# A change to a kernel

A Trainium2 kernel in Tile. Each change is traced through the code before it is run; then its result is given, and at the end why.

## The inputs

From the reference program:

~~~python
kernel_name = 'mk_adj_preln_d4_adj_256_8db07b'
~~~

The reference program's inputs, by name, type and shape:

~~~text
x: float32 [128, 64, 256]
adj: float32 [64, 64]
L0_gnn_Wg0: float32 [256, 256]
L0_gnn_bg0: float32 [256]
L0_gnn_Wg1: float32 [256, 256]
L0_gnn_bg1: float32 [256]
L0_gnn_Wih: float32 [4, 1024, 256]
L0_gnn_Whh: float32 [4, 1024, 256]
L0_gnn_bih: float32 [4, 1024]
L0_gnn_bhh: float32 [4, 1024]
L1_gnn_W_lin: float32 [256, 256]
L1_gnn_W_val: float32 [256, 256]
L1_gnn_a: float32 [4, 64]
L1_gnn_W_out: float32 [256, 256]
L1_gnn_src: int32 [512]
L1_gnn_dst: int32 [512]
L2_gnn_W1: float32 [512, 256]
L2_gnn_b1: float32 [512]
L2_gnn_g1: float32 [512]
L2_gnn_be1: float32 [512]
L2_gnn_W2: float32 [256, 512]
L2_gnn_b2: float32 [256]
L2_gnn_g2: float32 [256]
L2_gnn_be2: float32 [256]
L3_gnn_W: float32 [256, 256]
L3_gnn_a: float32 [512, 1]
~~~

## The kernel

This version passes the check below. Parts that the changes do not touch are left out, as marked.

~~~python
from contextlib import ExitStack
from itertools import chain
import concourse.bass as bass
import concourse.tile as tile
from concourse import mybir
from concourse.masks import make_identity
from concourse._compat import with_exitstack
F32 = mybir.dt.float32
BF16 = mybir.dt.bfloat16
F32R = mybir.dt.float32r
I32 = mybir.dt.int32
AF = mybir.ActivationFunctionType
ALU = mybir.AluOpType
AX = mybir.AxisListType
P = 128
T = 64
D = 256
HEADS = 4
E = 512
NE = E // P
MAX_SKIP = 4
NEG = -1.0e30
CHUNK = 512
UNIT = 1024
GROUP = 2048
@with_exitstack
def gnn_stack_kernel(ctx: ExitStack, tc: tile.TileContext, a: dict, out: bass.AP):
    nc = tc.nc
    NTOK = out.shape[0]
    NCH = NTOK // CHUNK
    NGR = NTOK // GROUP
    const = ctx.enter_context(tc.tile_pool(name="const", bufs=1))
    dram = ctx.enter_context(tc.tile_pool(name="dram", bufs=1, space=bass.MemoryType.DRAM))
    stat = ctx.enter_context(tc.tile_pool(name="stat", bufs=4))
    hpool = ctx.enter_context(tc.tile_pool(name="hpool", bufs=2))
    psums = {"banks": None}
    def bank():
        return psums["now"].tile([P, 512], F32, tag="bank", name="bank", bufs=psums["banks"])
    def pair_bank():
# ... lines 40 to 45 stand in the diff
    def token_tiles(ap, n=0):
        return ap[n * CHUNK : (n + 1) * CHUNK, :].rearrange("(i p) d -> p i d", p=P)
    bdA = const.tile([P, P], F32, tag="bdA", name="bdA")
    adj2 = const.tile([P, T], F32, tag="adj2", name="adj2")
    adjT2 = const.tile([P, T], F32, tag="adjT2", name="adjT2")
    nc.vector.memset(bdA, 0.0)
    ident = const.tile([P, P], F32, tag="ident", name="ident")
    make_identity(nc, ident)
    eps = const.tile([P, 1], F32, tag="eps", name="eps")
    nc.vector.memset(eps, 1e-5)
    def late(ins):
        tc.keep_in_program_order(ins)
    half_power = const.tile([P, 4], F32, tag="half_power", name="half_power")
    nc.gpsimd.memset(half_power, -0.5)
    class Norm:
        def __init__(self, xt, root_on_scalar=False, keep=late):
            self.xt, self.root_on_scalar, self.keep, self.h = xt, root_on_scalar, keep, None
            self.st = stat.tile([P, 4, 6], F32, tag="ln_st", name="ln_st")
            self.mv = stat.tile([P, 4, 2], F32, tag="ln_mv", name="ln_mv")
        def stats(self, i):
            self.keep(nc.vector.bn_stats(self.st[:, i, :], self.xt[:, i, :]))
            self.keep(nc.vector.bn_aggr(self.mv[:, i, :], self.st[:, i, :]))
        def roots(self):
            mv = self.mv
            rs = self.rs = stat.tile([P, 4], F32, tag="ln_rs", name="ln_rs")
            nm = self.nm = stat.tile([P, 4], F32, tag="ln_nm", name="ln_nm")
            if self.root_on_scalar:
                nc.scalar.activation(rs, mv[:, :, 1], AF.Sqrt, bias=eps)
                nc.vector.reciprocal(rs, rs)
                nc.vector.scalar_tensor_tensor(nm, mv[:, :, 0], -1.0, rs, ALU.mult, ALU.mult)
            else:
                nc.gpsimd.tensor_scalar(rs, mv[:, :, 1], 1e-5, None, ALU.add)
                nc.gpsimd.tensor_tensor(rs, rs, half_power, ALU.pow)
                nc.gpsimd.tensor_tensor(nm, mv[:, :, 0], rs, ALU.mult)
                nc.gpsimd.tensor_scalar(nm, nm, -1.0, None, ALU.mult)
        def scaled(self, i):
            if self.h is None:
                self.h = hpool.tile([P, 4, D], F32, tag="h", name="h")
            self.keep(
                nc.scalar.activation(
                    self.h[:, i, :],
                    self.xt[:, i, :],
                    AF.Relu,
                    bias=self.nm[:, i : i + 1],
                    scale=self.rs[:, i : i + 1],
                )
            )
        def placed(self, i):
            if self.h is None:
                self.h = hpool.tile([P, 4, D], F32, tag="h", name="h")
            self.keep(
                nc.gpsimd.tensor_scalar(
                    self.h[:, i, :],
                    self.xt[:, i, :],
                    self.rs[:, i : i + 1],
                    self.nm[:, i : i + 1],
                    ALU.mult,
# ... lines 103 to 111 stand in the diff
            return self.h
    def quarter_sums(v, s):
        a11, a12, a21, a22 = v[:, 0, :, 0, :], v[:, 1, :, 0, :], v[:, 0, :, 1, :], v[:, 1, :, 1, :]
        for o, x, y, op in (
            (s[:, 0], a21, a22, ALU.add),
            (s[:, 1], s[:, 0], a11, ALU.subtract),
            (s[:, 2], a12, s[:, 1], ALU.subtract),
            (a21, a11, a21, ALU.subtract),
        ):
            nc.gpsimd.tensor_tensor(o, x, y, op)
        return {1: a11, 2: a12, 3: s[:, 2], 4: a22, 5: s[:, 0], 6: s[:, 1], 7: a21}
    def aggregate(h, bd, dst):
        for c in range(2):
            p = bank()
            for i in range(4):
                mm(p[:, i * P : (i + 1) * P], h[:, i, c * P : (c + 1) * P], bd)
            nc.vector.tensor_copy(dst[:, c, :], p)
    def transpose_features(h, dst, ip, keep=None):
        p = bank()
        for i2 in range(2):
            for c in range(2):
                k = (i2 * 2 + c) * P
                ins = nc.tensor.transpose(p[:, k : k + P], h[:, 2 * ip + i2, c * P : (c + 1) * P], ident)
                if keep and k == 0:
                    keep(ins)
        nc.scalar.activation(
            dst[:, :, ip * 256 : (ip + 1) * 256].rearrange("p c (i t) -> p i c t", i=2),
            p.rearrange("p (i c t) -> p i c t", i=2, c=2),
            AF.Relu,
        )
    def add_transposed(xt, i0, src, col):
        p = bank()
        for i2 in range(2):
            for c in range(2):
                k = (i2 * 2 + c) * P
                ins = nc.tensor.transpose(
                    p[:, k : k + P], src[:, c, col + i2 * P : col + (i2 + 1) * P], ident
# ... lines 149 to 164 left out
    def late_tables():
        with ExitStack() as setup:
            s2 = setup.enter_context(tc.tile_pool(name="s2", bufs=1, side="right"))
# ... lines 168 to 175 left out
            for h in range(2):
                r = slice(h * T, (h + 1) * T)
                nc.vector.tensor_copy(eye[r, :], ident[r, r])
# ... lines 179 to 182 left out
            nc.vector.tensor_tensor(anT, adjT2, eye, ALU.add)
            yield
            deg = s2.tile([P, 3], F32, tag="deg", name="deg")
            diag = s2.tile([P, T], F32, tag="diag", name="diag")
            nc.vector.tensor_tensor(diag, an, eye, ALU.mult)
            nc.vector.tensor_reduce(deg[:, 0:1], anT, AX.X, ALU.add)
            nc.vector.tensor_reduce(deg[:, 1:2], an, AX.X, ALU.add)
            nc.vector.tensor_reduce(deg[:, 2:3], diag, AX.X, ALU.add)
# ... lines 191 to 201 left out
            p = bank()
            mm(p[:, :T], dinv_b[:T, :], ident[:T, :T])
# ... lines 204 to 208 left out
            p = bank()
            for c in range(2):
                for k in range(2):
                    mm(
# ... lines 213 to 238 left out
    def edge_tables():
        with ExitStack() as setup:
            s1 = setup.enter_context(tc.tile_pool(name="s1", bufs=1, side="right"))
            def wide(tag, dtype=F32):
                return s1.tile([P, E], dtype, tag=tag, name=tag)
            acol = s1.tile([P, 2], F32, tag="acol", name="acol")
            nc.sync.dma_start(out=acol, in_=a["a1"])
            ahalf = s1.tile([P, 2], F32, tag="ahalf", name="ahalf")
            for h in range(HEADS):
                for c in range(2):
                    at = h % 2 * T + c * 32
                    nc.sync.dma_start(
                        out=ahalf[32 * h : 32 * h + 32, c : c + 1], in_=a["a1"][at : at + 32, h // 2 : h // 2 + 1]
                    )
            src_i = wide("wide0", I32)
            nc.sync.dma_start(out=src_i, in_=a["src"].partition_broadcast(P))
            ecol_i = s1.tile([P, 2, NE], I32, tag="ecol_i", name="ecol_i")
            for k, name in enumerate(("src", "dst")):
                nc.sync.dma_start(out=ecol_i[:, k, :], in_=a[f"{name}_col"])
            iota_i = wide("wide1", I32)
            iota = wide("iota")
            nc.gpsimd.iota(iota_i, pattern=[[1, E]], base=0, channel_multiplier=0)
            node_i = s1.tile([P, 1], I32, tag="node_i", name="node_i")
            for h in range(2):
                nc.gpsimd.iota(node_i[h * T : (h + 1) * T, :], pattern=[[1, 1]], base=0, channel_multiplier=1)
            index_i = s1.tile([P, NE], I32, tag="index_i", name="index_i")
            nc.gpsimd.iota(index_i, pattern=[[P, NE]], base=0, channel_multiplier=1)
            yield
            nc.vector.memset(afield, 0.0)
            nc.vector.memset(keep, 0.0)
            sign = s1.tile([P, 2], F32, tag="sign", name="sign")
            nc.vector.tensor_scalar(sign, ahalf, 0.0, 2.0, ALU.is_ge, ALU.mult)
            nc.vector.tensor_scalar(sign, sign, -1.0, None, ALU.add)
            nc.vector.tensor_tensor(fold, sign[:, 0:1], sign[:, 1:2], ALU.mult)
            for h in range(HEADS):
                r = slice(32 * h, 32 * h + 32)
                nc.vector.tensor_copy(afield[r, 32 + h : 33 + h], sign[r, 1:2])
            yield
            wlin = s1.tile([P, 2, D], F32, tag="wlin", name="wlin")
            nc.sync.dma_start(out=wlin, in_=a["W_linT"])
# ... lines 279 to 288 stand in the diff
            signed = s1.tile([P, 2, D], F32, tag="signed", name="signed")
            wq = s1.tile([P, 2, D + HEADS], F32, tag="wq", name="wq")
            nc.vector.tensor_tensor(signed, wlin, arow.unsqueeze(1).to_broadcast([P, 2, D]), ALU.mult)
            nc.vector.tensor_reduce(
                wq[:, :, D:], signed.rearrange("p k (h d) -> p k h d", h=HEADS), AX.X, ALU.add
            )
            yield
            nc.vector.tensor_scalar(wq[:, :, D:], wq[:, :, D:], 0.25, None, ALU.mult)
            nc.scalar.activation(arow, arow, AF.Abs)
            for k in range(2):
                nc.vector.tensor_tensor(
                    wq[:, k, :D].rearrange("p (c h j) -> p h c j", c=2, h=HEADS),
                    wlin[:, k, :].rearrange("p (h c j) -> p h c j", c=2, h=HEADS),
                    arow.rearrange("p (h c j) -> p h c j", c=2, h=HEADS),
                    ALU.mult,
                )
            nc.sync.dma_start(out=wq_mem, in_=wq)
            node = s1.tile([P, 1], F32, tag="node", name="node")
            nc.vector.tensor_copy(node, node_i)
            yield
            nc.vector.tensor_copy(iota, iota_i)
            key_b = wide("wide2")
            nc.vector.tensor_copy(key_b, src_i)
            yield
            nc.vector.scalar_tensor_tensor(key_b, key_b, float(E), iota, ALU.mult, ALU.add)
            ecol = s1.tile([P, 2, NE], F32, tag="ecol", name="ecol")
            nc.vector.tensor_copy(ecol, ecol_i)
            index = s1.tile([P, NE], F32, tag="index", name="index")
            nc.vector.tensor_copy(index, index_i)
            key = s1.tile([P, NE], F32, tag="key", name="key")
            nc.vector.scalar_tensor_tensor(key, ecol[:, 0, :], float(E), index, ALU.mult, ALU.add)
            yield
            for k in range(NF):
                nc.sync.dma_start(
                    out=fields1[k].rearrange("(p r) c -> p (r c)", p=P).rearrange("p (k c) -> p k c", c=256),
                    in_=keep[:, :256].unsqueeze(1).to_broadcast([P, FIELD * T // P // 256, 256]),
# ... lines 325 to 338 left out
            for k, end in enumerate((src, dst)):
# ... lines 340 to 342 left out
                p = bank()
                for ec in range(NE):
                    mm(p, spread[:, ec, :], moved[:, ec, :], ec == 0, ec == NE - 1)
# ... lines 346 to 351 left out
            p = bank()
            for ec in range(NE):
                nc.tensor.transpose(p[:, ec * P : (ec + 1) * P], both[:, ec * P : (ec + 1) * P], ident)
# ... lines 355 to 392 left out
            p = bank()
            mm(p[:T, :], adj2[:T, :], src[:T, :])
# ... lines 395 to 397 left out
            p = bank()
            mm(p, ones[:T, :], dst[:T, :])
# ... lines 400 to 404 left out
    w0 = l0out.enter_context(tc.tile_pool(name="w0", bufs=1, side="right"))
    with ExitStack() as l0:
# ... lines 407 to 431 left out
        bias = w0.tile([P, MAX_SKIP, 8], F32, tag="bias", name="bias")
        bias2 = w0.tile([P, MAX_SKIP, 8], F32, tag="bias2", name="bias2")
        ones = w0.tile([P, P], F32, tag="ones", name="ones")
        nc.vector.memset(ones, 1.0)
        weights = {}
        with ExitStack() as conv:
            psums["now"] = conv.enter_context(
                tc.tile_pool(name="psum0", bufs=8, space=bass.MemoryType.PSUM, reuse_waits="tile")
            )
            def cpool(name, bufs):
                return conv.enter_context(tc.tile_pool(name=name, bufs=bufs, reuse_waits="tile"))
            xin = cpool("xin", 4)
            g0 = cpool("g0", 5)
            wc = cpool("wc", 1)
            hop = cpool("hop", 3)
            def load_x(n):
                xt = xin.tile([P, 4, D], F32, tag="xin", name="xin")
                nc.sync.dma_start(out=xt, in_=token_tiles(a["x"], n))
                return xt
            coming = {0: xin.tile([P, 4, D], F32, tag="xin", name="xin")}
            first_x = token_tiles(a["x"], 0)
            for i in range(4):
                nc.sync.dma_start(out=coming[0][:, i, :], in_=first_x[:, i, :])
            for src_, dst_ in (("adjT", adjT2), ("adj", adj2)):
                for h in range(2):
                    nc.scalar.dma_start(out=dst_[h * T : (h + 1) * T, :], in_=a[src_])
            coming[1] = load_x(1)
            wg0 = wc.tile([P, 2, D], F32, tag="wg0", name="wg0")
            nc.sync.dma_start(out=wg0, in_=a["Wg0"])
            bg0 = wc.tile([P, 2], F32, tag="bg0", name="bg0")
            nc.scalar.dma_start(out=bg0, in_=a["bg0"])
            wg1 = wc.tile([P, 2, D], F32, tag="wg1", name="wg1")
            nc.sync.dma_start(out=wg1, in_=a["Wg1"])
            bg1 = wc.tile([P, D], F32, tag="bg1", name="bg1")
            nc.scalar.dma_start(out=bg1, in_=a["bg1"].partition_broadcast(P))
            for n in (2, 3):
                coming[n] = load_x(n)
            nc.sync.dma_start(out=bias, in_=a["bih"])
            nc.sync.dma_start(out=bias2, in_=a["bhh"])
# ... lines 471 to 483 stand in the diff
                aggT = g0.tile([P, 2, CHUNK], F32, tag="aggT", name="aggT")
                h1T = g0.tile([P, 2, CHUNK], F32, tag="h1T", name="h1T")
                aggregate(h, bdA, aggT)
                yield
                for c in range(2):
                    p = bank()
                    for k in range(2):
                        mm(p, wg0[:, k, c * P : (c + 1) * P], aggT[:, k, :], k == 0, k == 1)
                    nc.vector.scalar_tensor_tensor(
                        h1T[:, c, :].rearrange("p (b t) -> p b t", t=T),
                        rsum_b,
                        bg0[:, c : c + 1],
                        p.rearrange("p (b t) -> p b t", t=T),
                        ALU.mult,
                        ALU.add,
                    )
                    nc.scalar.activation(h1T[:, c, :], h1T[:, c, :], AF.Relu)
                yield
                z = aggT.rearrange("p c t -> p (c t)").rearrange("p (i d) -> p i d", i=4)
                for ip in range(2):
                    p = bank()
                    for i2 in range(2):
                        i = 2 * ip + i2
                        for k in range(2):
                            mm(
                                p[:, i2 * D : (i2 + 1) * D],
                                h1T[:, k, i * P : (i + 1) * P],
                                wg1[:, k, :],
                                k == 0,
                                k == 1,
                            )
                    nc.vector.tensor_tensor(
                        z[:, 2 * ip : 2 * ip + 2, :],
                        p.rearrange("p (i d) -> p i d", i=2),
                        bg1.unsqueeze(1).to_broadcast([P, 2, D]),
                        ALU.add,
                    )
                yield
                if n < NCH // 2:
                    col = n % 2 * CHUNK
                    dst = hTs0[n // 4][:, n % 4 // 2, :, col : col + CHUNK]
                else:
                    dst = hop.tile([P, 2, CHUNK], F32, tag="hop", name="hop")
                for c in range(2):
                    p = bank()
                    for i in range(4):
                        mm(p[:, i * P : (i + 1) * P], z[:, i, c * P : (c + 1) * P], bdA)
                    nc.scalar.activation(dst[:, c, :], p, AF.Relu)
                if n >= NCH // 2:
                    nc.sync.dma_start(out=hmem[n], in_=dst)
            tables = chain(edge_tables(), late_tables())
            under_way = []
# ... lines 536 to 542 stand in the diff
                        next(tables, None)
# ... lines 544 to 550 stand in the diff
            tc.tile_pool(name="psuml", bufs=1, space=bass.MemoryType.PSUM, reuse_waits="tile")
        )
        psums["now"], psums["banks"] = psl, 2
        def lpool(name, bufs):
            return l0.enter_context(tc.tile_pool(name=name, bufs=bufs, reuse_waits="tile"))
        NMAX = 16 * (T // 3)
        xop = lpool("xop", 2)
        hop = lpool("hop2", 2)
        cp = lpool("cp", 2)
        gp = lpool("gp", 8)
        xres = l0out.enter_context(
            tc.tile_pool(name="xres", bufs=4, side="right", reuse_waits="tile")
        )
        class Step:
            def __init__(self, phase, w, g, b0, nb, t, state):
                self.phase, self.w, self.g, self.b0, self.nb, self.t, self.state = phase, w, g, b0, nb, t, state
                self.nw = T // w
                self.N = nb * self.nw
                self.hq = hTs0[g % 2].rearrange("p u k t -> p (u k) t")
                self.gates = (0, 2, 1, 3) if t else (0, 2, 3)
                self.act = {}
            def nodes(self, blocks, s):
                c0 = self.b0 * T
                if self.w == 3:
                    v = self.hq[:, blocks, c0 : c0 + self.nb * T].rearrange("p q (b t) -> p q b t", t=T)
                    return v[:, :, :, s : s + 61 : 3]
                return self.hq[:, blocks, c0 + s : c0 + self.nb * T - self.w + s + 1 : self.w]
            def as_nodes(self, ap):
                return ap.rearrange("p q (b n) -> p q b n", n=self.nw) if self.w == 3 else ap
            def prepare(self, beside):
                N, t = self.N, self.t
                apart = beside is not None and beside.t == 0 and beside.w > 1
                if apart and self.w > 2 and t == 0:
                    apart = False
                x = xop.tile([P, 7 * NMAX], F32, tag="x", name="xop")
                if self.w == 1:
# ... lines 587 to 626 left out
            def new_gate(self, q):
                N = self.N
                if self.w == 1:
                    ts = [gp.tile([P, 4 * NMAX], F32, tag="gate", name="gate")[:, : 2 * N] for _ in range(2)]
# ... lines 631 to 639 left out
            def func(self, q, out, in_, j):
                nc.scalar.activation(
# ... lines 642 to 644 left out
                    bias=bias[:, self.w - 1, 2 * q + j : 2 * q + j + 1],
                )
            def gate(self, q):
                N = self.N
                pa = psl.tile([P, 512], F32, tag="pa", name="pa", bufs=3)
                pb = psl.tile([P, 512], F32, tag="bank", name="pb", bufs=2)
# ... lines 651 to 732 left out
        def group_out(g, c):
            for u in range(2):
                n = 4 * g + 2 * u + c
                xt = residual.pop(n)
                for ip in range(2):
                    add_transposed(xt, 2 * ip, hTs0[g % 2][:, u], c * CHUNK + ip * 256)
# ... lines 739 to 744 left out
        def first_norms1(norms):
            for step in range(8):
                if step < 4:
                    for i in range(2):
                        norms[step // 2].stats(step % 2 * 2 + i)
# ... lines 750 to 767 left out
        for slot in range(len(tasks) + 2):
            new = tasks[slot] if slot < len(tasks) else None
            if slot == len(tasks):
                for _ in norm_steps:
# ... lines 772 to 774 left out
                for ip in range(2):
                    transpose_features(norms1[0].h, first_hT, ip, late)
            if new:
                step = steps[new[0]]
                one = step.gate(new[1])
                next(one)
            if len(flight) > 1:
                old = flight.pop(0)
                next(old[1], None)
                next(flight[-1][1])
            elif flight and not new:
                old = flight.pop(0)
# ... lines 787 to 791 left out
            if new:
                next(one)
                flight.append((new, one))
                at, k = new[0], new[2]
                while outs and outs[0][0] <= slot:
                    group_out(*outs.pop(0)[1:])
# ... lines 798 to 804 left out
            while later and later[0][0] <= slot:
                _, kind, n = later.pop(0)
                residual[n] = fetch_x(n)
            next(norm_steps, None)
            while later_weights and later_weights[0][0] <= slot:
                _, ph = later_weights.pop(0)
                weights["ih", ph] = Weights("ih", phases[ph], late)
            if old:
                (at, q, k), step = old[0], steps[old[0][0]]
                if k == len(step.gates) - 1:
                    if at + 1 == len(steps) or steps[at + 1].phase != step.phase:
                        phase_over(step.phase)
                    if step.phase == len(phases) - 1 and step.t == 1 and step.g == NGR - 1:
# ... lines 818 to 820 left out
                        for n in range(2):
                            xt = flat[:, n, :].rearrange("p (i d) -> p i d", i=4)
                            nc.sync.dma_start(out=xt, in_=xa[n])
                            norms1[n] = Norm(xt)
# ... lines 825 to 827 left out
        last_outs = [(g, c) for _, g, c in outs]
    psums["banks"] = None
    with ExitStack() as l1:
# ... lines 831 to 861 left out
        hTs, queries, values, scores, waiting = {}, {}, {}, {}, []
        sums_of, values_bank = {}, [None]
        vec, w12t = {}, {}
        def layer2_weights():
            w12 = ctx.enter_context(tc.tile_pool(name="w12", bufs=1, side="right"))
            w1T = w12.tile([P, 2, 512], F32, tag="w1T", name="w1T")
            nc.sync.dma_start(out=w1T, in_=a["W1T"])
# ... lines 869 to 871 left out
            w1Q = quarter_sums(w1T.rearrange("p k (q j m) -> p k q j m", q=2, j=2), w1S)
# ... lines 873 to 877 left out
            w12t.update(w1T=w1T, w2T=w2T, w1Q=w1Q, x_rs=x_rs, x_nm=x_nm)
        def sums1(m, tiles):
            if m >= NCH:
                return
            if m not in norms1:
                norms1[m] = Norm(coming1.pop(m))
            for i in tiles:
                norms1[m].stats(i)
            if tiles[-1] == 3:
                norms1[m].roots()
        def turn1(m):
# ... lines 889 to 891 left out
            for ip in range(2):
                transpose_features(norms1[m].h, hTs[m], ip, late)
        def project(it):
# ... lines 895 to 898 left out
            p = bank()
            if not i % 2:
                values_bank[0] = bank()
# ... lines 902 to 923 left out
            if i == 3 and n < NCH - KEPT:
                nc.gpsimd.dma_start(out=xv_mem[n], in_=values.pop(n))
# ... lines 926 to 948 left out
        def score(q, lrs):
            g, i = q // 8, q % 8
            if i == 0:
                scores[g] = bank()
# ... lines 953 to 963 left out
        def linear_part(g):
            s = sums_of.pop(g)
# ... lines 966 to 972 left out
        def edge_softmax(g):
# ... lines 974 to 999 left out
            p = bank()
            for ec in range(NE):
                ins = nc.tensor.transpose(p[:, ec * P : (ec + 1) * P], e[:, ec * P : (ec + 1) * P], ident)
# ... lines 1003 to 1061 left out
        def fetch(n):
            if n in values:
                xv = values.pop(n)
# ... lines 1065 to 1094 left out
        def weigh(n):
            xv, att = fetched.pop(n), turned.pop(n)
# ... lines 1097 to 1118 left out
        def put_out(n, yT, halves=(0, 1)):
            xt = fetched_x[n]
            for b in halves:
                p = bank()
# ... lines 1123 to 1154 left out
        def step_behind():
            while behind:
# ... lines 1157 to 1159 left out
                except StopIteration:
                    behind.pop(0)
# ... lines 1162 to 1169 left out
        def values_of(n, hold=False):
            one = (n, *weigh(n))
            if n == 6:
                step_behind()
                put_out(*split.pop(), (1,))
# ... lines 1175 to 1183 left out
            if n == 5:
                split.extend(weighed)
                put_out(*weighed.pop(), (0,))
# ... lines 1187 to 1191 left out
            weighed.append(one)
            if not hold:
                for _ in range(2 if n > 6 else 4):
                    if unnormed:
                        sums(*unnormed.pop(0), 7 <= n < 11)
        def flush_stores():
            while stores:
                m, xt = stores.pop()
                nc.sync.dma_start(out=xb[m], in_=xt)
        def flush_values():
            if weighed:
                put_out(*weighed.pop())
        split = []
        def next_score():
            q, lrs = waiting.pop(0)
# ... lines 1207 to 1210 left out
        def edges(q):
# ... lines 1212 to 1226 left out
            if last_outs:
                group_out(*last_outs.pop(0))
# ... lines 1229 to 1248 left out
        for q in range(NT // 2):
# ... lines 1250 to 1256 left out
            for _ in range(4 if last_one else 0):
# ... lines 1258 to 1262 left out
        def scale_x(n, xt, keep=late):
            h2[n] = hpool.tile([P, 4, D], F32, tag="h", name="h")
            for i in range(4):
                keep(
                    nc.scalar.activation(
# ... lines 1268 to 1270 left out
                        bias=w12t["x_nm"][:, n, i : i + 1],
# ... lines 1272 to 1274 left out
        for n in range(4, NCH):
            if n == 4:
                for _ in range(7):
# ... lines 1278 to 1282 left out
            if n - 10 in first_x2:
                scale_x(n - 10, first_x2.pop(n - 10))
# ... lines 1285 to 1287 left out
        while unnormed:
            sums(*unnormed.pop(0))
    l01.close()
    w1T, w2T, w1Q, x_rs, x_nm = (w12t[k] for k in ("w1T", "w2T", "w1Q", "x_rs", "x_nm"))
    with ExitStack() as l2:
# ... lines 1293 to 1296 left out
        xin2 = pool2("xin2", 4)
        def load_x2(n):
            xt = xin2.tile([P, 4, D], F32, tag="xin2", name="xin2")
            nc.sync.dma_start(out=xt, in_=xb[n])
            return xt
        class Fold:
            def __init__(self, stats, parts, bias, gamma, beta, tag):
                self.stats, self.vecs = stats, (bias, gamma, beta)
                for name, width in (("mv", 2), ("scale", 1), ("shift", 1), ("mean", 1)):
                    shape = [P, parts, 2] if width == 2 else [P, parts]
                    setattr(self, name, w2p.tile(shape, F32, tag=name + tag, name=name + tag))
            def sums(self, r, keep):
                for m in range(r.start, r.stop):
                    keep(
                        nc.vector.bn_aggr(
                            self.mv[:, m, :], self.stats[:, m, :, :].rearrange("p n s -> p (n s)")
                        )
                    )
            def of(self, r, summed=False, keep=late):
                if not summed:
                    self.sums(r, keep)
                bias, gamma, beta = (v[:, r] for v in self.vecs)
                scale, mean, shift = self.scale[:, r], self.mean[:, r], self.shift[:, r]
                keep(nc.scalar.activation(scale, self.mv[:, r, 1], AF.Sqrt, bias=eps))
                keep(nc.vector.tensor_tensor(mean, self.mv[:, r, 0], bias, ALU.add))
                keep(nc.vector.tensor_tensor(mean, bias, mean, ALU.subtract))
# ... lines 1323 to 1332 left out
        hs = [
            [hsp.tile([P, 2, CHUNK], F32, tag="hs", name=f"h{n}_{k}") for k in range(2)]
            for n in range(NCH)
        ]
        with ExitStack() as dense2:
# ... lines 1338 to 1342 left out
            def product(parts, targets):
                first_one = True
                for i, (lhs, x, last_one) in enumerate(parts):
# ... lines 1346 to 1352 left out
                    targets = [(k, p, False) for k, p, _ in targets]
            def quarters(parts, dst, ready, split=False):
                pa = ps2.tile([P, 512], F32, tag="pa", name="pa", bufs=3)
                pb = ps2.tile([P, 512], F32, tag="bank", name="pb", bufs=2)
# ... lines 1357 to 1395 left out
            with ExitStack() as first_dense:
                sides1 = first_dense.enter_context(tc.tile_pool(name="sides1", bufs=2, reuse_waits="tile"))
                def aggregated(n):
# ... lines 1399 to 1405 left out
                    h = h2.pop(n)
                    for c in range(2):
                        p = bank()
                        for i in range(4):
                            mm(p[:, i * P : (i + 1) * P], h[:, i, c * P : (c + 1) * P], bdH)
# ... lines 1411 to 1424 left out
                scale_x(2, coming2.pop(2))
                aggregated(1)
                scale_x(3, coming2.pop(3))
# ... lines 1428 to 1431 left out
                for slot, (pr, m2) in enumerate(tasks):
# ... lines 1433 to 1435 left out
                    one = first_layer(pr, m2)
                    next(one)
                    if flight:
                        next(flight[-1])
                    if len(flight) > 1:
                        next(flight.pop(0), None)
                    if n + 3 < NCH:
                        coming2[n + 3] = load_x2(n + 3)
                    if n + 1 < NCH:
                        scale_x(n + 1, coming2.pop(n + 1))
                    if n < NCH:
                        aggregated(n)
                    next(one)
                    flight.append(one)
                def relu(pr, kb, us=(0, 1)):
                    for u in us:
                        for k in range(2):
                            m = 2 * kb + k
                            v = hs[2 * pr + u][kb][:, k, :]
                            nc.scalar.activation(
# ... lines 1456 to 1458 left out
                                bias=fold1.shift[:, m : m + 1],
                                scale=fold1.scale[:, m : m + 1],
                            )
                early = xin2.tile([P, 2, CHUNK], F32, tag="xin2", name="early")
# ... lines 1463 to 1471 left out
                next(flight.pop(0), None)
                relu(0, 0, (1,))
                begin(0)
                next(flight.pop(0), None)
# ... lines 1476 to 1518 left out
            for pr in range(2, NP):
# ... lines 1520 to 1523 left out
                one = second_layer(pr, False)
                next(one)
                next(flight[-1])
                next(flight.pop(0), None)
                next(one)
                flight.append(one)
            next(flight[-1])
            next(flight.pop(0), None)
            next(flight.pop(0), None)
# ... lines 1533 to 1552 left out
        def first_norm():
# ... lines 1554 to 1559 left out
            h = norms[0] = as_tokens(v)
            hT = t2.tile([P, 2, CHUNK], F32, tag="aggT2", name="hT3")
            hT3[0] = hT
            for ip in range(2):
                r = slice(ip * 256, (ip + 1) * 256)
                late(nc.vector.tensor_scalar(
                    o[:, 0, r], v[:, 0, r], scale2[:, 0:1], shift2[:, 0:1], ALU.mult, ALU.add
                ))
                late(nc.scalar.activation(
                    o[:, 1, r], v[:, 1, r], AF.Identity, bias=shift2[:, 1:2], scale=scale2[:, 1:2]
                ))
            def add(ip):
                p = bank()
                for i in range(2):
                    for c in range(2):
                        k = (2 * ip + i) * P
                        ins = nc.tensor.transpose(
                            p[:, (2 * i + c) * P : (2 * i + c + 1) * P], o[:, c, k : k + P], ident
                        )
                        if i + c == 0:
                            late(ins)
                flat = xt[:, 2 * ip : 2 * ip + 2, :].rearrange("p i d -> p (i d)")
                late(nc.vector.tensor_tensor(flat, p, flat, ALU.add))
            def sums(ip):
                i2 = slice(2 * ip, 2 * ip + 2)
                for i in (2 * ip, 2 * ip + 1):
                    late(nc.vector.bn_stats(st[:, i, :], xt[:, i, :]))
                    late(nc.vector.bn_aggr(mv[:, i, :], st[:, i, :]))
                late(nc.scalar.activation(rs[:, i2], mv[:, i2, 1], AF.Sqrt, bias=eps))
            def root(ip):
                i2 = slice(2 * ip, 2 * ip + 2)
                late(nc.vector.reciprocal(rs[:, i2], rs[:, i2]))
                late(nc.vector.scalar_tensor_tensor(
                    nm[:, i2], mv[:, i2, 0], -1.0, rs[:, i2], ALU.mult, ALU.mult
                ))
                for i in (2 * ip, 2 * ip + 1):
# ... lines 1596 to 1601 stand in the diff
            root(0)
            sums(1)
            root(1)
# ... lines 1605 to 1610 stand in the diff
                        ins = nc.tensor.transpose(
                            p[:, (2 * i + c) * P : (2 * i + c + 1) * P],
                            h[:, 2 * ip + i, c * P : (c + 1) * P],
                            ident,
                        )
                        if i + c == 0:
                            late(ins)
                late(nc.scalar.activation(
                    hT[:, :, ip * 256 : (ip + 1) * 256].rearrange("p c (i t) -> p i c t", i=2),
                    p.rearrange("p (i c t) -> p i c t", i=2, c=2),
                    AF.Relu,
                ))
                yield
        os3 = {}
        def scale_o(n):
            half = (0, 1) if n % 2 == 0 else (1, 0)
            o = os3[n] = xin2.tile([P, 2, CHUNK], F32, tag="xin2", name="o")
            v = hs[n][0]
            for c in range(2 if n else 0):
                late(nc.gpsimd.tensor_scalar(
                    o[:, c, :], v[:, half[c], :], scale2[:, c : c + 1], shift2[:, c : c + 1], ALU.mult, ALU.add
                ))
        def second_norm(n):
            xt, v = xts[n], hs[n][0]
            o = os3.pop(n)
            p = pair_bank()
            for i in range(4):
                for c in range(2):
                    k = (i % 2 * 2 + c) * P
                    ins = nc.tensor.transpose(p[:, i // 2, k : k + P], o[:, c, i * P : (i + 1) * P], ident)
                    if i + c == 0:
                        late(ins)
            flat = xt.rearrange("p i d -> p (i d)")
            keep = late
            late(nc.vector.tensor_tensor(flat, p.rearrange("p b d -> p (b d)"), flat, ALU.add))
            yield
# ... lines 1647 to 1654 left out
            if n < 3:
                keep(nc.scalar.activation(rs, mv[:, :, 1], AF.Sqrt, bias=eps))
# ... lines 1657 to 1664 left out
            for i in range(4):
# ... lines 1666 to 1669 left out
                else:
                    nc.scalar.activation(
                        h[:, i, :], xt[:, i, :], AF.Identity, bias=nm[:, i : i + 1], scale=rs[:, i : i + 1]
                    )
        def features(n):
            h = norms.pop(n)
            p = pair_bank()
            for i in range(4):
                for c in range(2):
                    k = i % 2 * 2 * P + c * P
                    ins = nc.tensor.transpose(p[:, i // 2, k : k + P], h[:, i, c * P : (c + 1) * P], ident)
# ... lines 1681 to 1689 left out
        def project3(n, tiles):
# ... lines 1691 to 1693 left out
            for i in tiles:
                p = bank()
                for k in range(2):
                    mm(
# ... lines 1698 to 1705 left out
        def spread(n):
            wh = att3[n][0]
            hT3.pop(n)
# ... lines 1709 to 1715 left out
        def dense_scores(n):
            wh, across = att3[n][0], spreads.pop(n)
            p = bank()
# ... lines 1719 to 1731 left out
            for i in range(4):
                nc.scalar.activation(
                    e[:, i, :], e[:, i, :], AF.Exp, bias=nmx[:, i : i + 1], accum_out=den[:, i : i + 1]
# ... lines 1735 to 1737 left out
        def turn(n):
            e = att3[n][1]
            p = bank()
            for i in range(4):
                ins = nc.tensor.transpose(p[:T, i * P : (i + 1) * P], e[:, i, :], ident)
                if not i:
                    late(ins)
            f = att3[n][1] = fields[n % 2]
            for h in range(2):
                r = slice(h * T, (h + 1) * T)
                late((nc.scalar.copy if h else nc.vector.tensor_copy)(
                    f[r, :, r], p[:T, :].rearrange("p (i j) -> p i j", i=4)[:, :, r]
                ))
        def dense_values(n):
            wh, f, den = att3.pop(n)
            xt = xts.pop(n)
            p = pair_bank()
            for i in range(4):
                ins = nc.tensor.matmul(
                    p[:, i // 2, i % 2 * D : (i % 2 + 1) * D], f[:, i, :], wh[:, i, :D], start=True, stop=True
                )
                if not i:
                    late(ins)
            for i in range(4):
                nc.vector.scalar_tensor_tensor(
                    xt[:, i, :],
                    p[:, i // 2, i % 2 * D : (i % 2 + 1) * D],
                    den[:, i : i + 1],
                    xt[:, i, :],
                    ALU.mult,
                    ALU.add,
                )
                if n == NCH - 1 and i % 2:
                    nc.sync.dma_start(
                        out=token_tiles(out, n)[:, i - 1 : i + 1, :], in_=xt[:, i - 1 : i + 1, :]
                    )
            if n < NCH - 1:
# ... lines 1775 to 1781 stand in the diff
        second = second_norm(1)
        next(second)
        next(second)
        for _ in start:
            pass
# ... lines 1787 to 1800 stand in the diff
        run(second_norm(3))
        scale_o(5)
        coming = second_norm(4)
        next(coming)
        for n in range(1, NCH + 2):
            if n + 5 < NCH:
                fetch(n + 5)
# ... lines 1808 to 1815 stand in the diff
                project3(n, (0, 1, 2, 3))
                spread(n)
# ... lines 1818 to 1823 stand in the diff
                coming = second_norm(n + 4)
                next(coming)
def _laid_out(i):
    import numpy as np
    def rows(w):
        return w.reshape(-1, 128, w.shape[-1]).transpose(1, 0, 2)
    def column(v):
        return v.reshape(-1, 128).T
    def gates(w):
        return w.transpose(0, 2, 1).reshape(4, 2, 128, 1024).transpose(2, 0, 1, 3)
    i = {k: np.asarray(v) for k, v in i.items()}
    l0, l1, l2, l3 = ({k[7:]: v for k, v in i.items() if k.startswith(f"L{n}_")} for n in range(4))
    laid = {
        "x": i["x"].reshape(-1, 256),
        "adj": i["adj"],
        "adjT": i["adj"].T,
        "Wg0": rows(l0["Wg0"]),
        "Wg1": rows(l0["Wg1"]),
        "bg0": column(l0["bg0"]),
        "bg1": l0["bg1"],
        "WihT": gates(l0["Wih"]),
        "WhhT": gates(l0["Whh"]),
        "bih": l0["bih"].reshape(4, 8, 128).transpose(2, 0, 1),
        "bhh": l0["bhh"].reshape(4, 8, 128).transpose(2, 0, 1),
        "W_linT": rows(l1["W_lin"].T),
        "W_valT": rows(l1["W_val"].T),
        "W_outT": rows(l1["W_out"].T),
        "a1": column(l1["a"]),
        "src": l1["src"],
        "dst": l1["dst"],
        "src_col": column(l1["src"]),
        "dst_col": column(l1["dst"]),
        "W1T": rows(l2["W1"].T),
        "W2T": rows(l2["W2"].T),
        "W3": rows(l3["W"]),
        "W3T": rows(l3["W"].T),
# ... lines 1860 to 1864 left out
def kernel(**inputs):
# ... lines 1866 to 1871 left out
    for name, v in laid.items():
        arrays[f"in_{name}"] = v
        args[name] = nc.dram_tensor(
            f"in_{name}", v.shape, mybir.dt.from_np(v.dtype), kind="ExternalInput"
        ).ap()
    shape = np.shape(inputs["x"])
    out = nc.dram_tensor("out_x", laid["x"].shape, F32, kind="ExternalOutput").ap()
# ... lines 1879 to 1881 left out
    return np.asarray(r.results[0]["out_x"]).reshape(shape)
~~~

## The check

Each version is built for the chip and then run in the instruction-level simulator with its race detector on. The run must end, and the outputs must be finite and agree with the reference within bounds. A version can fail by a data race, a semaphore race, a deadlock, NaN or inf, wrong values, a read of memory that it has not written, or a refusal by the build. The simulator fills memory that was never written with NaN and refuses most reads of bytes that still belong to an earlier tile. Tile gives a tile its slot at its first write; tiles of one tag take their slots in the order in which the code first writes them, while other ready work may be reordered; a deadlock over slots is found when the kernel is built.

## Change 1, to the kernel above

~~~diff
--- before.py
+++ after.py
@@ -40,6 +40,10 @@
         return psums["now"].tile([P, 2, 512], F32, tag="pair", name="pair", bufs=2)
     def mm(o, lhsT, rhs, start=True, stop=True):
         nc.tensor.matmul(o, lhsT, rhs, start=start, stop=stop)
+    def turn_over(lhsT, rhs, times):
+        p = bank()
+        for _ in range(times):
+            late(nc.tensor.matmul(p[:, : rhs.shape[-1]], lhsT, rhs, start=True, stop=True))
     xa = [dram.tile([P, 4, D], F32, tag=f"xa{n}", name=f"xa{n}") for n in range(NCH)]
     xv_mem = [dram.tile([P, 4, D], F32, tag=f"xv{n}", name=f"xv{n}") for n in range(NCH)]
     xb = [dram.tile([P, 4, D], F32, tag=f"xb{n}", name=f"xb{n}") for n in range(NCH)]
@@ -103,9 +107,7 @@
                     ALU.add,
                 )
             )
-        def all(self):
-            for i in range(4):
-                self.stats(i)
+        def finished(self):
             self.roots()
             for i in range(4):
                 self.scaled(i)
@@ -279,10 +281,11 @@
             diag = s1.tile([P, 2, P], F32, tag="diag_a", name="diag_a")
             for c in range(2):
                 nc.vector.tensor_scalar(diag[:, c, :], ident, acol[:, c : c + 1], None, ALU.mult)
-            yield
+            for _ in range(4):
+                yield
             p = bank()
             for c in range(2):
-                mm(p[:, c * P : (c + 1) * P], ones, diag[:, c, :])
+                late(nc.tensor.matmul(p[:, c * P : (c + 1) * P], ones, diag[:, c, :], start=True, stop=True))
             arow = s1.tile([P, D], F32, tag="arow", name="arow")
             nc.scalar.copy(arow, p[:, :D])
             yield
@@ -471,13 +474,20 @@
             for h in range(2):
                 r = slice(h * T, (h + 1) * T)
                 nc.gpsimd.tensor_copy(bdA[r, r], adjT2[r, :])
+            turn_over(ones, ones, 4)
             rsum = wc.tile([P, T], F32, tag="rsum", name="rsum")
             p = bank()
-            mm(p[:, :T], ones[:T, :], adjT2[:T, :])
+            late(nc.tensor.matmul(p[:, :T], ones[:T, :], adjT2[:T, :], start=True, stop=True))
+            turn_over(ones, ones, 8)
             nc.vector.tensor_copy(rsum, p[:, :T])
             rsum_b = rsum.unsqueeze(1).to_broadcast([P, 8, T])
             def graph_convolutions(n):
-                h = Norm(coming.pop(n), True).all()
+                norm = Norm(coming.pop(n), True)
+                for i in range(4):
+                    norm.stats(i)
+                    if n == 1 and i == 1:
+                        yield
+                h = norm.finished()
                 if 4 <= n + 3 < NCH:
                     coming[n + 3] = load_x(n + 3)
                 yield
@@ -536,7 +546,10 @@
             for n in range(NCH + 4):
                 if n < NCH:
                     under_way.append(graph_convolutions(n))
-                for one in under_way[-1:] + under_way[:-1] if n < NCH else list(under_way):
+                turns = under_way[-1:] + under_way[:-1] if n < NCH else list(under_way)
+                if n == 1:
+                    turns += under_way[-1:]
+                for one in turns:
                     if next(one, 0) == 0:
                         under_way.remove(one)
                     if n >= 3:
@@ -544,7 +557,7 @@
                 if n == 2:
                     weights["ih", 0], weights["ih", 1] = Weights("ih", 1), Weights("ih", 2)
                     weights["hh", 1] = Weights("hh", 2)
-                    nc.vector.tensor_tensor(bias, bias, bias2, ALU.add)
+                    late(nc.vector.tensor_tensor(bias, bias, bias2, ALU.add))
             for _ in tables:
                 pass
         psl = l0.enter_context(
@@ -1596,6 +1609,7 @@
                     late(nc.scalar.activation(
                         h[:, i, :], xt[:, i, :], AF.Identity, bias=nm[:, i : i + 1], scale=rs[:, i : i + 1]
                     ))
+            turn_over(ident, w1T[:, 0, :], 4)
             add(0)
             sums(0)
             add(1)
@@ -1605,6 +1619,7 @@
             yield
             norms.pop(0)
             for ip in range(2):
+                turn_over(ident, w1T[:, 0, : 256 if ip else 512], 1 if ip else 2)
                 p = bank()
                 for i in range(2):
                     for c in range(2):
@@ -1775,7 +1790,7 @@
                 nc.sync.dma_start(out=token_tiles(out, n), in_=xt)
         for n in range(4):
             fetch(n)
-        for n in range(3):
+        for n in range(5):
             scale_o(n)
         start = first_norm()
         next(start)
@@ -1787,14 +1802,12 @@
         project3(0, (0, 1))
         for _ in second:
             pass
-        scale_o(3)
         def run(stage):
             for _ in stage:
                 pass
         for n in (4, 5):
             fetch(n)
         run(second_norm(2))
-        scale_o(4)
         project3(0, (2, 3))
         spread(0)
         features(1)
@@ -1808,8 +1821,6 @@
             if n <= NCH:
                 dense_scores(n - 1)
             next(coming, None)
-            if n >= 2:
-                dense_values(n - 2)
             if n + 1 < NCH:
                 features(n + 1)
             if n < NCH:
@@ -1818,6 +1829,8 @@
             run(coming)
             if n + 5 < NCH:
                 scale_o(n + 5)
+            if n >= 2:
+                dense_values(n - 2)
             if n <= NCH:
                 turn(n - 1)
             if n + 4 < NCH:
~~~

### Trace

1. The hunks, in order.
- H1: new `turn_over`: one PSUM tile of tag "bank", `times` matmuls into `p[:, : rhs.shape[-1]]`, never read.
- H2: `Norm.all` becomes `finished`, without the stats loop.
- H3: `edge_tables` yields four times instead of once; the `arow` matmuls are wrapped in `late`.
- H4: two `turn_over(ones, ones, ·)` around the `rsum` matmul in psum0; `graph_convolutions` runs stats itself and yields once more for n == 1.
- H5: at n == 1 the newest generator gets a second turn.
- H6: the `bias` add is wrapped in `late`.
- H7, H8: `turn_over(ident, w1T[:, 0, ...])` in `first_norm`, last-phase "bank" tag.
- H9, H10: `scale_o(3)` and `scale_o(4)` move up into `range(5)`; tag "xin2".
- H11: `dense_values(n - 2)` moves behind `scale_o(n + 5)`; tags "pair", the `xts` tag, `fields`.

2. `turn_over` operands. `ones` and `ident` are [128,128] fp32 in SBUF. `w1T[:, 0, :]` is [128,512], so the output is 512 fp32, exactly one 2 KiB bank. The 256-wide slice fills half a bank. `late` is defined below `turn_over` but is resolved at call time, after its definition. `ones` is written by `nc.vector.memset(ones, 1.0)` before `conv` opens. `w1T` is written by the DMA in `layer2_weights`, and its pool is entered on `ctx`, so it is alive in `first_norm`. Each matmul has start=True, which per the Trainium skill, PSUM — Partial Sum Buffer, clears written-bits only in the bank holding the output; that bank belongs to the dummy tile alone. All operands are legal and written.

3. H4, banks. psum0 has `bufs=8`. Order of first writes: dummy (4 matmuls), `p` for `rsum`, dummy (8 matmuls), then `tensor_copy(rsum, p[:, :T])`. At most three of eight slots are held, and the second dummy does not alias `p`, since `p` is live until the copy. No cycle forms here.

4. H2, H4, H5, run by hand. Let G be the generator, with stages S (norm), A (aggregate), B, C, D.
- n=0: turns [G0]; G0 runs four stats, `finished`, then yields.
- n=1: turns [G1, G0, G1]. G1 runs stats 0 and 1 and yields; G0 runs A; G1 runs stats 2 and 3, `finished`, `load_x(4)`, then yields.
- n=2: [G2, G0, G1], as before the change.
The yield sits after `norm.stats(1)`, so all four `mv[:, i, :]` are written before `roots()`. G1 ends round 1 at the same stage as before. A bare `yield` gives None, and `None == 0` is false, so no generator is removed early. The "h" tag (bufs 2): h0 is read in A of G0, now even before h1 is written. Other users of `Norm.all` are not printed; `sums1` and `first_norms1` call `stats` and `roots` directly. This part holds.

5. H3, H6. The extra yields only delay table work by three `next(tables, None)` calls, and `for _ in tables: pass` drains the rest. The `p` in `edge_tables` is allocated, written and copied to `arow` between two yields. `bias` and `bias2` are loaded before the loop. `late` adds ordering along program order only, so it adds no backward edge.

6. H7, H8, banks. The pool behind `psums["now"]` in the last phase is in left-out lines. "pair" takes 2 × 2 = 4 banks. Each dummy has no reader, so it is released after its own last matmul. `turn_over(..., 4)` precedes `add(0)`, and in H8 the dummy precedes `p = bank()`. A dummy can wait for an earlier bank whose readers come earlier in the program, which is a forward wait.

7. H11. Does the later `dense_values(n - 2)` read anything overwritten? It reads `f = fields[n % 2]` for index n−2, filled by `turn(n-2)` in the previous trip. `turn(n - 1)` still follows it and fills the other field. At n=2, `dense_values(0)` reads fields[0] and `turn(1)` writes fields[1]. At the last trip, n = NCH+1, `dense_values(NCH-1)` still runs. `features(n + 1)` now takes its pair before `dense_values`; each pair is consumed inside its own function, and `second_norm` consumes its pair before its first yield. One more `wh` is live: `project3(n)` now writes wh[n] while wh[n−2] and wh[n−1] are unread, three instead of two. The allocation of `wh` is in left-out lines, so its depth is not decided here. `fetch(n + 5)` stood before `dense_values` in both versions.

8. H9, H10, the "xin2" tag. `xin2 = pool2("xin2", 4)`, and `scale_o` allocates `xin2.tile([P, 2, CHUNK], F32, tag="xin2", name="o")`: four slots of 4 KiB per partition. First writes decide the slot order.
- `scale_o(0)` writes nothing, because `range(2 if n else 0)` is empty at n = 0. o0 is first written in `first_norm` by `tensor_scalar(o[:, 0, r], v[:, 0, r], ...)`. The line binding `o` there is left out, but `second_norm` starts at 1, so `first_norm` is the only printed place that can use `os3[0]`.
- Before: o1, o2 written, then o0, then `second_norm(1)` reads o1, then o3, then o4. At most three or four live.
- After: o1, o2, o3, o4 are written on GpSimd first and hold all four slots. o0 is the fifth first write and needs a release.

9. Who releases? o1 is released after the eight transposes in `second_norm(1)`. Their data inputs are o1, `ident` and a pair slot, none depending on o0. Could they run ahead of `first_norm`? The first of them is wrapped: `if i + c == 0: late(ins)`. In `add(0)` the first transpose of o0 is wrapped in the same way, and `start = first_norm(); next(start)` comes before `second = second_norm(1); next(second)`. Both are TensorE instructions under `tc.keep_in_program_order`, and the Trainium skill, PSUM — Partial Sum Buffer, states that matmuls start and complete in program order. The exact reach of `keep_in_program_order` is not printed; read by its name, it keeps the o1 transpose behind the o0 transpose. The cycle is then:
- the write of o0 waits for an "xin2" slot;
- the slot waits for the transposes of o1 (o2, o3, o4 are read later still, under the same `late`);
- the first transpose of o1 stays behind the first transpose in `add(0)`;
- that transpose reads `o[:, c, k : k + P]` of o0, which is unwritten.
No printed line frees a slot earlier. The body of `fetch` in this phase is left out; if it also used "xin2" the count would only be worse.

10. Weighing. Steps 2 to 6 close. Step 7 leaves the depth of `wh` open, and it would be met later. Step 8 and 9 give five tiles for four slots, with the releasing transposes pinned behind the reader of the fifth. This cycle does not depend on timing and is found when the kernel is built. The remaining doubt is that `o` in `first_norm` is bound in an unseen line and might not come from `os3[0]`. The forecast is a deadlock over "xin2" slots.

Verdict before the run: it deadlocks (chance of passing: 27 in 100).

### Result

The version deadlocked.

~~~text
DeadlockException: Deadlock detected!
Tile o_11974 (needed by I-11993, InstActivation from kernel.py::1581) is waiting for a slot of tag 'xin2' of pool 'xin2' (bufs=4); all of that tag's slots are held by o_11975, o_11978, o_11981, o_11984.
If the tiles on a line above must be live at the same time, raise bufs= for their tag or give some of them another tag.
  line 1892, in kernel: with tile.TileContext(nc) as tc:
~~~

## Trying a fix

Steps 8 and 9 found it: `o_11974` is o0, refused at line 1581 in `first_norm`; the four holders of 'xin2' (bufs=4), `o_11975`, `o_11978`, `o_11981` and `o_11984`, are o1 to o4. A repair must write o4 only after `second_norm(1)` in the code.

~~~diff
--- before.py
+++ after.py
@@ -1791,5 +1791,5 @@
         for n in range(4):
             fetch(n)
-        for n in range(5):
+        for n in range(4):
             scale_o(n)
         start = first_norm()
@@ -1803,4 +1803,5 @@
         for _ in second:
             pass
+        scale_o(4)
         def run(stage):
             for _ in stage:
~~~

With o1, o2 and o3 written first, o0 is the fourth first write and takes the last slot. o4 is the fifth and waits for readers of o0 or o1, all earlier in the code. o3 and o4 both stay earlier than before the change. The main risk is a second fault: `project3(n)` now comes before `dense_values(n - 2)`, so three `wh` tiles are live in a tag of unprinted depth. Chance of passing: 66 in 100.

The patched version passed the check.

The patch cures the fault: o0 takes the fourth slot and o4 waits on earlier readers. It gives up o4's lead over `first_norm` and `second_norm(1)`. "must write o4 only after `second_norm(1)`" is too strong: `add(0)` and `add(1)` read o0 before the first printed yield of `first_norm`, so a write of o4 after `next(start)` would also wait only for readers earlier in the code. Lines 1554 to 1559 are left out. The doubt over `wh` did not show; no hunk was tested alone, nor the patched version on a chip.

## Why change 1 failed

The rule is the check's: a tile gets its slot at its first write, and tiles of one tag are first written in code order. A first write beyond `bufs` may therefore wait only for readers that do not themselves wait for it. Before the change, `range(3)` left two written tiles ahead of o0, so o0 found a free slot, and the later tiles came behind readers already in the code.

On a chip. The build stops while the instructions are being ordered, so no program exists and nothing reaches a chip.

The trace in hindsight. The forecast was right, and by the real cause. Steps 8 and 9 decided it, and both hold.

Step 8 rested on a left-out line binding `o` in `first_norm`; the message settles that an "xin2" tile is what waits, though at the activation rather than at the quoted `tensor_scalar`. Step 9 read `keep_in_program_order` by its name; the deadlock fits that reading, but the message does not print the edge. Steps 6 and 7 left pool depths open. The patched version keeps the `turn_over` calls and the later `dense_values`, so the doubt over `wh` is closed for this check.

To carry over. When allocations of one tag are hoisted ahead of their consumers, list the first writes in code order, not the `tile()` calls, and count live tiles against `bufs`. A tile allocated first but written later queues behind the others, and it deadlocks if they hold every slot and none of them can be released before it is written; here their readers are ordered behind its reader.
